# A change to a kernel

A Trainium2 kernel in raw Bass. Each change is traced through the code before it is run; then its result is given, and at the end why.

## The inputs

The reference program's inputs, by name, type and shape:

~~~text
x: float32 [1250, 512]
src: int32 [21250]
dst: int32 [21250]
edge_attr_128: float32 [21250, 128]
edge_attr_64: float32 [21250, 64]
L0_gnn_W_e: float32 [64, 512]
L0_gnn_b_e: float32 [512]
L0_gnn_W1: float32 [512, 1024]
L0_gnn_b1: float32 [1024]
L0_gnn_g1: float32 [1024]
L0_gnn_beta1: float32 [1024]
L0_gnn_W2: float32 [1024, 512]
L0_gnn_b2: float32 [512]
L0_gnn_g2: float32 [512]
L0_gnn_beta2: float32 [512]
L0_gnn_eps: float32 []
L1_gnn_W1: float32 [512, 640]
L1_gnn_b1: float32 [512]
L1_gnn_W2: float32 [512, 512]
L1_gnn_b2: float32 [512]
L1_gnn_W_ih: float32 [1536, 512]
L1_gnn_W_hh: float32 [1536, 512]
L1_gnn_b_ih: float32 [1536]
L1_gnn_b_hh: float32 [1536]
L1_gnn_gamma: float32 [512]
L1_gnn_beta: float32 [512]
L1_gnn_run_mean: float32 [512]
L1_gnn_run_var: float32 [512]
~~~

## The kernel

This version passes the check below. Parts that the changes do not touch are left out, as marked.

~~~python
from contextlib import ExitStack
import concourse.bass as bass
from concourse import mybir
F32 = mybir.dt.float32
F32R = mybir.dt.float32r
I32 = mybir.dt.int32
ALU = mybir.AluOpType
ACT = mybir.ActivationFunctionType
P = 128
N, E, D = 1250, 21250, 512
ED0, ED1 = 64, 128
H0 = 2 * D
EPS = 1e-5
KD = D // P
KH = H0 // P
GROUP = 12
TILES = -(-E // P)
GROUPS = -(-TILES // GROUP)
CHUNK = 4
CHUNKS = -(-TILES // CHUNK)
STEPS = -(-TILES // 2)
BLOCKS = -(-N // P)
RAW, ADD_BANKS, PLACE_BANKS, MSG, HOT, RING = 14, 2, 3, 6, 3, 3
SUM_LAG = 2
TURN_X = 3
BE_HI, BE_LO, WITH_BE = 64, 96, 97
COPY_AFTER, TURN_AFTER, ADD_AFTER = 0, 1, 1
FIN = 4
XB = 2
XQ = BLOCKS // XB
NODE_CHUNKS = [(0, 4 * P), (4 * P, 3 * P), (7 * P, N - 7 * P)]
LAST_PIECES = [(0, P), (P, 3 * P), (4 * P, 3 * P), (7 * P, N - 7 * P)]
AHEAD = 2
COLS = {}
for _name, _k in (("b1", KH), ("g1", KH), ("beta1", KH), ("b2", KD), ("g2", KD), ("beta2", KD),
                  ("b_ih", 3 * KD), ("b_hh", 3 * KD), ("gamma", KD), ("beta", KD),
                  ("run_mean", KD), ("run_var", KD), ("eps", 1)):
    COLS[_name] = (sum(w for _, w in COLS.values()), _k)
NCOLS = sum(w for _, w in COLS.values())
KB = 1024
def rows_in(block):
    return min(P, N - block * P)
def blocks_of(q):
    at, w = NODE_CHUNKS[q]
    return range(at // P, -(-(at + w) // P))
def gnn_program(nc, x, src, dst, attr0, attr1, W_e, b_e, W1, W2, V1h, V1e, v_b1, V2, v_b2, Wg, cols, out):
    with ExitStack() as ctx:
        base = -(-nc.sbuf_base // 64) * 64
        A0 = base + 10 * KB + KB // 2
        B0 = A0 + 64 * KB
        def at(name, shape, dt, offset):
            return nc.alloc_sbuf_tensor_at(name, shape, dt, offset=offset)
        def sem(name):
            return ctx.enter_context(nc.semaphore(name))
        def psum(name, shape):
            return ctx.enter_context(nc.psum_tensor(name, shape, F32))
        small = [base]
        def keep(name, width, dt=F32, parts=P):
            t = at(name, [parts, width], dt, small[0])
            small[0] += -(-width * 4 // 64) * 64
            assert small[0] <= A0, name
            return t
# ... lines 63 to 70 left out
        ones_r = keep("ones_r", 2, F32R)
        zero = keep("zero", 1)
# ... lines 73 to 80 left out
        base_sb = keep("base_sb", GROUPS)
        base_i = keep("base_i", GROUPS, I32)
        left_n = keep("left_n", 4)
        any_left = keep("any_left", 1, I32)
# ... lines 85 to 88 left out
        def vec(name, k=0):
            return col[:, COLS[name][0] + k:COLS[name][0] + k + 1]
        W1_hi = at("W1_hi", [P, KD, H0], F32R, A0)
        W1_lo = at("W1_lo", [P, KD, H0], F32R, A0 + 16 * KB)
        W2_hi = at("W2_hi", [P, KH, D], F32R, A0 + 32 * KB)
        W2_lo = at("W2_lo", [P, KH, D], F32R, A0 + 48 * KB)
        W1_raw = at("W1_raw", [P, KD, H0], F32, A0 + 16 * KB)
        W2_raw = at("W2_raw", [P, KH, D], F32, A0 + 48 * KB)
        x_in = at("x_in", [P, BLOCKS, D], F32, A0 + 32 * KB)
        iota_i = at("iota_i", [P, P], I32, B0 + 126 * KB)
        be_raw = at("be_raw", [WITH_BE, D], F32, B0 + 112 * KB)
        be_hi = at("be_hi", [WITH_BE, D], F32R, B0 + 114 * KB)
        be_lo = at("be_lo", [WITH_BE, D], F32, B0 + 116 * KB)
        agg = [at("agg0", [P, KD, N], F32, B0 + 20 * KB), at("agg1", [P, KD, N], F32, B0)]
        raw = [[at(f"raw{L}_{i}", [P, RAW // 2, D], F32, offset) for i, offset in enumerate(halves)]
               for L, halves in enumerate(((A0, B0), (B0 + 80 * KB, B0 + 108 * KB)))]
        attr = [at("attr0_sb", [P, RING, CHUNK * P], F32, B0 + 42 * KB),
                at("attr1_sb", [P, RING, CHUNK * P], F32, A0 + 20 * KB)]
        attr_hl = at("attr_hl", [P, RING, CHUNK * P], F32R, B0 + 48 * KB)
        attr_hi = at("attr_hi", [P, RING, CHUNK * P], F32R, B0 + 32 * KB)
        attr_lo = at("attr_lo", [P, RING, CHUNK * P], F32R, B0 + 20 * KB)
        msg_hi = [at("msg_hi0", [P, MSG, D], F32R, B0 + 68 * KB), at("msg_hi1", [P, MSG, D], F32R, A0 + 40 * KB)]
        msg_whole = at("msg_whole", [P, MSG, D], F32, B0 + 68 * KB)
        msg_lo = [at("msg_lo0", [P, MSG, D], F32R, B0 + 80 * KB), at("msg_lo1", [P, MSG, D], F32R, B0 + 96 * KB)]
        hot = [at("hot0", [P, HOT, CHUNK, P], F32R, B0 + 92 * KB), at("hot1", [P, HOT, CHUNK, P], F32R, A0 + 34 * KB)]
        sums = [at("sums0", [P, 2, D], F32, B0 + 54 * KB), at("sums1", [P, 2, D], F32, A0 + 52 * KB)]
        lf_msg = [at("lf_msg0", [P, D], F32, B0 + 60 * KB), at("lf_msg1", [P, D], F32, B0 + 38 * KB)]
        lf_hot = [at("lf_hot0", [P, P], F32, B0 + 18 * KB), at("lf_hot1", [P, P], F32, B0 + 94 * KB)]
        We_raw = at("We_raw", [P, D], F32, B0 + 62 * KB)
        attr_1 = at("attr_1", [WITH_BE, RING, CHUNK * P], F32R, B0 + 104 * KB)
        We_hi = at("We_hi", [WITH_BE, D], F32R, B0 + 64 * KB)
        We_lh = at("We_lh", [P, D], F32R, B0 + 66 * KB)
        V1e_sb = at("V1e_sb", [P, D], F32, A0 + 28 * KB)
        V1e_hi = at("V1e_hi", [P, D], F32R, A0 + 30 * KB)
        V1e_lo = at("V1e_lo", [P, D], F32R, A0 + 26 * KB)
        h_hi = at("h_hi", [P, KD, N], F32R, B0)
        h_lo = at("h_lo", [P, KD, N], F32R, B0 + 20 * KB)
        s_hi = at("s_hi", [P, KH, N], F32R, B0 + 40 * KB)
        s_lo = at("s_lo", [P, KH, N], F32R, B0 + 80 * KB)
        pre = at("pre", [P, 2, N], F32, B0 + 120 * KB)
        y_t = at("y_t", [P, KD, N], F32, B0)
        rows = at("rows", [P, BLOCKS, D], F32, A0)
        V1h_raw = at("V1h_raw", [P, KD, D], F32, A0 + 20 * KB)
        V1h_hi = at("V1h_hi", [P, KD, D], F32R, B0 + 20 * KB)
        V1h_lo = at("V1h_lo", [P, KD, D], F32R, B0 + 28 * KB)
        x1_hi = at("x1_hi", [P, KD, N], F32R, B0 + 40 * KB)
        x1_lo = at("x1_lo", [P, KD, N], F32R, B0 + 60 * KB)
        table_sb = at("table_sb", [P, 2, D], F32, A0 + 56 * KB)
        vb1_bc = at("vb1_bc", [P, D], F32, B0 + 36 * KB)
        lnx = at("lnx", [P, 2, D], F32, B0 + 96 * KB)
        V2_raw = at("V2_raw", [P, KD, D], F32, A0 + 56 * KB)
        V2_hi = at("V2_hi", [P, KD, D], F32R, B0 + 100 * KB)
        V2_lo = at("V2_lo", [P, KD, D], F32R, B0 + 108 * KB)
        r_hi = at("r_hi", [P, KD, N], F32R, B0 + 80 * KB)
        r_lo = at("r_lo", [P, KD, N], F32R, B0)
        deg_r = at("deg_r", [2, N], F32R, B0 + 128 * KB)
        v_b2_raw = at("v_b2_raw", [2, D], F32, B0 + 38 * KB)
        m_hi = at("m_hi", [P, KD, N], F32R, A0 + 32 * KB)
        m_lo = [at(f"m_lo{q}", [P, KD, w], F32R, offset)
                for q, ((_, w), offset) in enumerate(zip(NODE_CHUNKS, (B0 + 32 * KB, A0 + 52 * KB, A0 + 58 * KB)))]
        Wg_raw = at("Wg_raw", [P, 2 * KD * 3 * P], F32, A0 + 20 * KB)
        Wg_hi = [at("Wg_hi0", [P, 2, KD, 3, P], F32R, B0 + 20 * KB), at("Wg_hi1", [P, 2, KD, 3, P], F32R, B0 + 8 * KB)]
        Wg_lo = [at("Wg_lo0", [P, 2, KD, 3, P], F32R, B0 + 116 * KB), at("Wg_lo1", [P, 2, KD, 3, P], F32R, B0 + 80 * KB)]
        Wn_hi = at("Wn_hi", [P, KD, P], F32R, B0 + 100 * KB)
        Wn_lo = at("Wn_lo", [P, KD, P], F32R, B0 + 102 * KB)
        h_n0 = at("h_n0", [P, N], F32, A0 + 8 * KB)
        Wh_raw = at("Wh_raw", [P, KD * 3 * P], F32, B0 + 122 * KB)
        g_r = at("g_r", [P, 2, 512], F32, B0)
# ... lines 157 to 164 left out
        table_dram = nc.dram_tensor("table_dram", [N, D], F32).ap()
# ... lines 166 to 170 left out
        degree_bank = bank[7]
# ... lines 172 to 180 left out
        left_ready, left_counted, flag_ready = map(sem, ("left_ready", "left_counted", "flag_ready"))
        eps_ready, x_turned, agg_start, agg_zero = map(sem, ("eps_ready", "x_turned", "agg_start", "agg_zero"))
# ... lines 183 to 191 left out
        degree_added = sem("degree_added")
# ... lines 193 to 202 left out
        dve_step = sem("dve_step")
        (add_mm, added, relued, low, hot_ready, summed, window_copied, window_turned, window_added,
         attr_high, attr_split) = ([sem(f"{n}{L}") for L in range(2)] for n in (
             "add_mm", "added", "relued", "low", "hot_ready", "summed", "window_copied", "window_turned",
             "window_added", "attr_high", "attr_split"))
        placed, primed = ([sem(f"{n}{L}") for L in range(2)] for n in ("placed", "primed"))
# ... lines 209 to 213 left out
                "lf_summed", "lf_copied", "lf_turned", "lf_added"))
        attr_dram, attr_parts = [attr0, attr1], [ED0, ED1]
        left_value = any_left[0:1, 0:1]
        def wait(engine, semaphore, value):
            if not isinstance(value, int) or value > 0:
                engine.wait_ge(semaphore, value)
        def wait_gathered(engine, L, t):
            before = L * len(range(t % RAW, TILES, RAW))
            engine.wait_ge(gathered[t % RAW], (before + t // RAW + 1) * 16)
        def odd(t):
            return t % 2 == 1
        def rows_of(L, t):
            slot = t % RAW
            return raw[L][slot * 2 // RAW][:, slot % (RAW // 2), :]
        def whole(L, t):
            return L == 0 and t % 4 == 3
        def lows(L, tiles):
            return len([t for t in range(tiles) if not whole(L, t)])
        def step_tiles(j):
            return range(2 * j, min(TILES, 2 * j + 2))
        def edge_bank(t):
            i = t // 2
            return place_bank[i % PLACE_BANKS] if odd(t) else add_bank[i % ADD_BANKS]
        def last_step(g):
            return (min(TILES, (g + 1) * GROUP) - 1) // 2
        def chunk_tiles(c):
            return range(c * CHUNK, min(TILES, (c + 1) * CHUNK))
        def chunk_done(c):
            return chunk_tiles(c).stop
        def pieces(n):
            w = NODE_CHUNKS[n % 3][1]
            return [(0, w)] if n < 3 * KD - 1 else [(at, min(P, w - at)) for at in range(0, w, P)]
        def feature_major(b):
            return b[:, :].rearrange("p (k n) -> p k n", k=KD)
        block = ctx.enter_context(nc.Block())
        @block.sync
        def _(sp):
            def load_chunk(L, c):
                parts = attr_parts[L]
                wait(sp, attr_split[L], c - RING + 1)
                sp.dma_start(attr[L][0:parts, c % RING, :], attr_dram[L][:, c * CHUNK * P:(c + 1) * CHUNK * P]
                             ).then_inc(attr_in[L][c % RING], 16)
            def load_leftover_attr(L):
                sp.wait_ge(flag_ready, 1)
                left = sp.value_load(left_value, min_val=0, max_val=1)
                with sp.If(left > 0):
                    with sp.Fori(0, TILES) as t:
                        sp.wait_ge(lf_free[L], t + 1)
                        sp.dma_start(attr[L][0:attr_parts[L], 0, 0:P],
                                     attr_dram[L][:, bass.ds(t * P, P)]).then_inc(lf_attr_in[L], 16)
                    sp.wait_ge(agg_done[L], 1)
# ... lines 265 to 321 left out
        def _(pool):
            def in_register(name, value):
                pool.reg_mov(counts[name], pool.to_reg(value))
                return counts[name]
            counts = {name: pool.alloc_register(f"count_{name}") for name in ("one", "other")}
            def wait_table(L):
                if L == 0:
                    pool.wait_ge(src_in, 16)
                else:
                    for i in range(2):
                        pool.wait_ge(table_out[i], 16 * (BLOCKS // 2))
            def gather(L, t):
                if L == 1:
                    wait_table(1)
                elif t == 2:
                    pool.wait_ge(attr_in[0][0], 16)
                if t >= RAW and odd(t):
                    pool.wait_ge(placed[L], (t - RAW) // 2 + 1)
                elif t >= RAW:
                    pool.wait_ge(low[L], lows(L, t - RAW + 1))
                pool.indirect_dma_start(rows_of(L, t), None, tables[L],
                                        bass.IndirectOffsetOnAxis(ap=src_sb[:, t:t + 1], axis=0)
                                        ).then_inc(gathered[t % RAW], 16)
            def gather_leftover(L):
                pool.wait_ge(flag_ready, 1)
                left = pool.value_load(left_value, min_val=0, max_val=1)
                with pool.If(left > 0):
                    with pool.Fori(0, TILES) as t:
                        pool.wait_ge(lf_free[L], t + 1)
                        nc.gpsimd.tensor_copy(lf_idx[:, :], src_sb[:, bass.ds(t, 1)]).then_inc(lf_idx_ready[L], 1)
                        copied = in_register("one", t + 1)
                        wait_table(L)
                        pool.wait_ge(lf_idx_ready[L], copied)
                        pool.indirect_dma_start(rows_of(L, RAW // 2), None, tables[L],
                                                bass.IndirectOffsetOnAxis(ap=lf_idx[:, :], axis=0)
                                                ).then_inc(lf_gathered[L], 16)
            def rstd(n, slot):
                pool.wait_ge(var_ready, n)
                nc.gpsimd.tensor_tensor(moments[:, slot * 4 + 2:slot * 4 + 3], moments[:, slot * 4 + 1:slot * 4 + 2],
                                        minus_half[:, 0:1], ALU.pow).then_inc(rstd_ready, 1)
            nc.gpsimd.iota(iota_i[:, :], [[1, P]], base=0, channel_multiplier=0).then_inc(pool_consts, 1)
            nc.gpsimd.memset(minus_half[:, :], -0.5).then_inc(pool_consts, 1)
            nc.gpsimd.memset(ones[:, :], 1.0).then_inc(pool_consts, 1)
            nc.gpsimd.memset(zero[:, :], 0.0).then_inc(pool_consts, 1)
            nc.gpsimd.memset(ident[:, :], 0.0).then_inc(pool_consts, 1)
            pool.wait_ge(pool_consts, 5)
            nc.gpsimd.affine_select(out=ident[:, :], in_=ident[:, :], compare_op=ALU.not_equal, fill=1.0, base=0,
                                    pattern=[[-1, P]], channel_multiplier=1).then_inc(pool_consts, 1)
            pool.wait_ge(src_in, 16)
            n = 0
            for L in range(2):
                for t in range(TILES):
                    gather(L, t)
                gather_leftover(L)
                if L == 0:
                    for c in range(KH + KD):
                        n += 1
                        rstd(n, c % 2)
                else:
                    n += 1
                    pool.wait_ge(var_ready, n)
                    nc.gpsimd.tensor_tensor(bn_scale[:, :], bn_scale[:, :], minus_half[:, :],
                                            ALU.pow).then_inc(rstd_ready, 1)
                for b in range(BLOCKS):
                    n += 1
                    rstd(n, b % 2)
        @block.tensor
        def _(pe):
            def product(acc, terms, start=True, stop=True):
                passes = [(a, b) for a_hi, a_lo, b_hi, b_lo in terms for a, b in ((a_hi, b_hi), (a_hi, b_lo), (a_lo, b_hi))]
                for i, (a, b) in enumerate(passes):
                    mm = nc.tensor.matmul(acc, a, b, start=start and i == 0,
                                          stop=stop and i == len(passes) - 1)
                return mm
            def keep_busy(turns):
                for _ in range(turns):
                    nc.tensor.transpose(bank[3][:, 0:P], ident[:, :], ident[:, :])
            def edge_product(L, t):
                i, c, ks = t // 2, t // CHUNK, slice(t % CHUNK * P, (t % CHUNK + 1) * P)
# ... lines 401 to 404 left out
                else:
                    wait(pe, added[L], i - ADD_BANKS + 1)
                if L == 0:
                    passes = [(attr_1[:, c % RING, ks], We_hi[:, :]), (attr_hl[:, c % RING, ks], We_lh[:, :])]
# ... lines 409 to 411 left out
                for n, (features, W) in enumerate(passes):
                    mm = nc.tensor.matmul(edge_bank(t), features, W, start=n == 0 and not odd(t),
                                          stop=n == len(passes) - 1, skip_group_check=odd(t))
                mm.then_inc(add_mm[L], 1)
            def prime(L):
                anything = (We_hi[0:1, :], x1_hi[0:1, 0, 0:D])[L]
                for b in place_bank:
                    mm = nc.tensor.matmul(b, ones_row[:, :], anything, start=True, stop=True)
                mm.then_inc(primed[L], 1)
                if L == 0:
                    keep_busy(12)
            def sum_product(L, t):
                g, c = t // GROUP, t // CHUNK
                start, stop = t % GROUP == 0, t % GROUP == GROUP - 1 or t == TILES - 1
                if whole(L, t):
                    pe.wait_ge(relued[L], t + 1)
                else:
                    pe.wait_ge(low[L], lows(L, t + 1))
                if t % CHUNK == 0:
                    pe.wait_ge(hot_ready[L], c + 1)
                if start:
                    wait(pe, window_added[L], g - 1)
                acc, h = sum_bank[g % 2], hot[L][:, c % HOT, t % CHUNK, :]
                if whole(L, t):
                    mm = nc.tensor.matmul(acc, h.bitcast(F32), msg_whole[:, t % MSG, :], start=start, stop=stop)
                else:
                    nc.tensor.matmul(acc, h, msg_hi[L][:, t % MSG, :], start=start, stop=False)
                    mm = nc.tensor.matmul(acc, h, msg_lo[L][:, t % MSG, :], start=False, stop=stop)
                if L == 1 and t == chunk_tiles(c).stop - 1:
                    mm = degrees(c)
                mm.then_inc(summed[L], 1)
            def degrees(c):
                tiles = chunk_tiles(c)
                g = tiles.start // GROUP
                if tiles.start % GROUP == 0:
                    wait(pe, degree_added, g)
                for t in tiles:
                    stop = t % GROUP == GROUP - 1 or t == TILES - 1
                    mm = nc.tensor.matmul(degree_bank[0:2, 0:P], ones_r[:, :], hot[1][:, c % HOT, t % CHUNK, :],
                                          start=t % GROUP == 0, stop=stop)
                return mm
            def turn_window(L, g):
                pe.wait_ge(window_copied[L], g + 1)
                for k in range(KD):
                    tr = nc.tensor.transpose(sum_bank[g % 2][:, k * P:(k + 1) * P], sums[L][:, g % 2, k * P:(k + 1) * P],
                                             ident[:, :])
                tr.then_inc(window_turned[L], 1)
            def turn_x(b):
                pe.wait_ge(x_in_done[b // XB], 16)
                if b == 0:
                    pe.wait_ge(base_copied, 1)
                else:
                    pe.wait_ge(agg_start, b)
                for k in range(KD):
                    tr = nc.tensor.transpose(start_bank[:, k * P:(k + 1) * P], x_in[:, b, k * P:(k + 1) * P], ident[:, :])
                tr.then_inc(x_turned, 1)
            def edges(L):
                prime(L)
                if L == 1:
                    pe.wait_ge(h_n_out, 3)
                for j in range(STEPS + SUM_LAG + TURN_AFTER):
                    if j < STEPS:
                        for t in step_tiles(j):
                            edge_product(L, t)
                    if L == 0 and j == TURN_X + BLOCKS + 1:
                        pe.wait_ge(left_ready, 1)
                        pe.wait_ge(agg_start, BLOCKS)
                        nc.tensor.matmul(misc[0:1, 16:17], left_n[:, 0:1], ones[:, 0:1], start=True,
                                         stop=True).then_inc(left_counted, 1)
                    if 0 <= j - SUM_LAG < STEPS:
                        for t in step_tiles(j - SUM_LAG):
                            sum_product(L, t)
                    if L == 0 and 0 <= j - TURN_X < BLOCKS:
                        turn_x(j - TURN_X)
                    for g in range(GROUPS):
                        if last_step(g) + SUM_LAG + TURN_AFTER == j:
                            turn_window(L, g)
            def leftover(L):
                pe.wait_ge(flag_ready, 1)
                left = pe.value_load(left_value, min_val=0, max_val=1)
                with pe.If(left > 0):
                    K, W = attr_parts[L], (We_raw, V1e_sb)[L]
                    with pe.Fori(0, TILES) as t:
# ... lines 495 to 497 left out
                        if L == 0:
                            mm = nc.tensor.matmul(lf_bank[:, :], ones[BE_HI:BE_HI + 1, :], be_raw[BE_HI:BE_HI + 1, :],
                                                  start=False, stop=True)
                        mm.then_inc(lf_mm[L], 1)
                        for b in range(BLOCKS):
                            pe.wait_ge(lf_hot_ready[L], t * BLOCKS + b + 1)
                            mm = nc.tensor.matmul(sum_bank[0][:, :], lf_hot[L][:, :], lf_msg[L][:, :], start=True, stop=True)
                            if L == 1:
                                mm = nc.tensor.matmul(degree_bank[0:2, 0:P], ones[:, 0:2], lf_hot[L][:, :], start=True, stop=True)
                            mm.then_inc(lf_summed[L], 1)
                            pe.wait_ge(lf_copied[L], t * BLOCKS + b + 1)
                            for k in range(KD):
# ... lines 510 to 512 left out
                    pe.wait_ge(agg_done[L], 1)
            def first_product(L, q, acc, terms, start):
                for k, term in enumerate(terms):
                    pe.wait_ge(agg_low[L], q * KD + k + 1)
                    mm = product(acc, [term], start=start and k == 0, stop=k == len(terms) - 1)
                return mm
# ... lines 519 to 529 left out
            for W_hi, W_lo, X_hi, X_lo, K, M in ((W1_hi, W1_lo, h_hi, h_lo, KD, KH), (W2_hi, W2_lo, s_hi, s_lo, KH, KD)):
                def terms(m, q, chunks):
                    ms, (a, w) = slice(m * P, (m + 1) * P), NODE_CHUNKS[q]
                    return [(W_hi[:, k, ms], W_lo[:, k, ms], X_hi[:, k, a:a + w], X_lo[:, k, a:a + w]) for k in chunks]
# ... lines 534 to 542 left out
                for i, (m, q) in enumerate(each):
# ... lines 544 to 548 left out
                    if K == KD and m == 0:
                        first_product(0, q, acc, terms(m, q, range(K)), True).then_inc(mlp_mm, 1)
                    elif i < early:
                        product(acc, terms(m, q, [K - 2, K - 1]), start=False).then_inc(mlp_mm, 1)
                    else:
                        product(acc, terms(m, q, range(K))).then_inc(mlp_mm, 1)
                    n += 1
            def add_back(t, k):
                return nc.tensor.matmul(bank[t][:, k * P:(k + 1) * P], y_t[:, k, t * P:(t + 1) * P], ident[:, :],
                                        start=False, stop=True)
# ... lines 559 to 583 left out
            for t in range(BLOCKS + 3):
# ... lines 585 to 601 left out
                if b >= 0:
# ... lines 603 to 605 left out
                    if b >= 2:
                        pe.wait_ge(table_ready, b - 1)
                    acc, nodes = bank[4 + b % 2][0:r, :], slice(b * P, b * P + r)
                    pe.wait_ge(x1_high, b + 1)
                    for k in range(KD):
                        nc.tensor.matmul(acc, x1_hi[:, k, nodes], V1h_hi[:, k, :], start=k == 0, stop=False)
                        nc.tensor.matmul(acc, x1_hi[:, k, nodes], V1h_lo[:, k, :], start=False, stop=False)
                    pe.wait_ge(x1_low, b + 1)
                    for k in range(KD):
                        mm = nc.tensor.matmul(acc, x1_lo[:, k, nodes], V1h_hi[:, k, :], start=False, stop=k == KD - 1)
                    mm.then_inc(table_mm, 1)
            pe.wait_ge(table_ready, BLOCKS)
            pe.wait_ge(wn_split, 1)
            for q, (a, w) in enumerate(NODE_CHUNKS):
                product(h_n_bank[q][:, 0:w],
                        [(Wn_hi[:, k, :], Wn_lo[:, k, :], x1_hi[:, k, a:a + w], x1_lo[:, k, a:a + w]) for k in range(KD)]
                        ).then_inc(h_n_mm, 1)
            pe.wait_ge(v1e_split, 1)
            edges(1)
            leftover(1)
            def gate(m, q, source, g):
                a, w = NODE_CHUNKS[q]
                X_hi = (m_hi, x1_hi)[source][:, :, a:a + w]
                X_lo = m_lo[q][:, :, :] if source == 0 else x1_lo[:, :, a:a + w]
                return [(Wg_hi[m % 2][:, source, k, g, :], Wg_lo[m % 2][:, source, k, g, :],
                         X_hi[:, k, :], X_lo[:, k, :]) for k in range(KD)]
            pe.wait_ge(low[1], TILES)
            pe.wait_ge(wh_split, 1)
            w = NODE_CHUNKS[0][1]
            product(bank[0][:, 0:w], gate(0, 0, 1, 0), stop=False)
            product(bank[3][:, 0:w], gate(0, 0, 1, 1), stop=False)
            n = 0
            for m in range(KD):
                ms = slice(m * P, (m + 1) * P)
                pe.wait_ge(v2_split, m + 1)
                for q, (a, w) in enumerate(NODE_CHUNKS):
                    if m == 0:
                        pe.wait_ge(vb2_split, 1)
                    if n >= 3:
                        pe.wait_ge(m_low, n - 2)
                    acc = bank[4 + n % 3][:, 0:w]
                    nc.tensor.matmul(acc, v_b2_hl[:, ms], deg_r[:, a:a + w], start=True, stop=False)
                    terms = [(V2_hi[:, k, ms], V2_lo[:, k, ms], r_hi[:, k, a:a + w], r_lo[:, k, a:a + w]) for k in range(KD)]
                    mm = first_product(1, q, acc, terms, False) if m == 0 else product(acc, terms, start=False)
                    mm.then_inc(m_mm, 1)
                    n += 1
            def turn_back(blocks):
                for b in blocks:
                    r = rows_in(b)
                    if b >= 8:
                        pe.wait_ge(fin_ready, b - 3)
                    for k in range(KD):
                        tr = nc.tensor.transpose(last_bank[b][0:r, k * P:(k + 1) * P], bn_t[:, k, b * P:b * P + r], ident[:, :])
                    tr.then_inc(fin_turned, 1)
            n = 0
# ... lines 661 to 699 left out
        def _(act):
            def copy(to, of):
                return nc.scalar.activation(to, of, ACT.Copy)
            def copy_window(L, g):
                act.wait_ge(summed[L], min(TILES, (g + 1) * GROUP))
                if g >= 2:
                    act.wait_ge(window_turned[L], g - 1)
                copy(sums[L][:, g % 2, :], sum_bank[g % 2]).then_inc(window_copied[L], 1)
            def high_features(L, c):
                act.wait_ge(attr_in[L][c % RING], (c // RING + 1) * 16)
                if c >= RING:
                    act.wait_ge(add_mm[L], chunk_done(c - RING))
                parts = attr_parts[L]
                copy((attr_hl, attr_hi)[L][0:parts, c % RING, :], attr[L][0:parts, c % RING, :]).then_inc(attr_high[L], 1)
                if L == 0:
                    copy(attr_1[0:ED0, c % RING, :], attr[0][0:ED0, c % RING, :]).then_inc(attr_high[0], 1)
            def place(L, t):
                i = t // 2
                wait_gathered(act, L, t)
                if i == 0:
                    act.wait_ge(primed[L], 1)
                elif i >= PLACE_BANKS:
                    last = t - 2 * PLACE_BANKS
                    if whole(L, last):
                        act.wait_ge(relued[L], last + 1)
                    else:
                        act.wait_ge(low[L], lows(L, last + 1))
                copy(edge_bank(t), rows_of(L, t)).then_inc(placed[L], 1)
            def message_high(L, t):
                if odd(t):
                    act.wait_ge(add_mm[L], t + 1)
                else:
                    act.wait_ge(added[L], t // 2 + 1)
                wait(act, summed[L], t - MSG + 1)
                to = msg_whole if whole(L, t) else msg_hi[L]
                nc.scalar.activation(to[:, t % MSG, :], edge_bank(t) if odd(t) else rows_of(L, t),
                                     ACT.Relu).then_inc(relued[L], 1)
            def start_sums(b):
                r = rows_in(b)
                act.wait_ge(x_turned, b + 1)
                if b == 0:
                    act.wait_ge(eps_ready, 1)
                nc.scalar.activation(agg[0][:, :, b * P:b * P + r], feature_major(start_bank)[:, :, 0:r], ACT.Identity,
                                     scale=one_eps[:, 0:1]).then_inc(agg_start, 1)
            def edges(L):
                if L == 1:
                    act.wait_ge(table_mm, BLOCKS)
                for c in range(2):
                    high_features(L, c)
                if L == 1:
                    for q, (a, w) in enumerate(NODE_CHUNKS):
                        act.wait_ge(h_n_mm, q + 1)
                        copy(h_n0[:, a:a + w], h_n_bank[q][:, 0:w]).then_inc(h_n_out, 1)
                place(L, 1)
                for j in range(STEPS + SUM_LAG + COPY_AFTER):
                    if 0 < j <= STEPS and 2 * j - 1 < TILES:
                        message_high(L, 2 * j - 1)
                    if 2 * j + 3 < TILES:
                        place(L, 2 * j + 3)
                    if 2 * j < TILES:
                        message_high(L, 2 * j)
                    if L == 0 and 0 <= j - TURN_X < BLOCKS:
                        start_sums(j - TURN_X)
                    if odd(j) and 2 <= (j + 3) // 2 < CHUNKS:
                        high_features(L, (j + 3) // 2)
                    for g in range(GROUPS):
                        if last_step(g) + SUM_LAG + COPY_AFTER == j:
                            copy_window(L, g)
            def high_of_sums(L, hi):
                act.wait_ge(agg_done[L], 1)
                for a, w in NODE_CHUNKS:
                    for k in range(KD):
                        copy(hi[:, k, a:a + w], agg[L][:, k, a:a + w]).then_inc(agg_high[L], 1)
            act.dma_start(dst_i[:, :], dst).then_inc(dst_in, 16)
            for h in range(2):
# ... lines 775 to 779 left out
            def silu(c):
                act.wait_ge(bn_ready, c + 1)
                if c == KH + KD - 1:
                    act.wait_ge(mlp_out, 3 * (KH + KD))
                to = pre[:, c % 2, :] if c < KH else y_t[:, c - KH, :]
                at4 = 4 * (c % 2)
                for a, w in LAST_PIECES if c == KH + KD - 1 else [(0, N)]:
                    nc.scalar.activation(to[:, a:a + w], pre[:, c % 2, a:a + w], ACT.Silu, scale=moments[:, at4 + 2:at4 + 3],
                                         bias=moments[:, at4 + 3:at4 + 4]).then_inc(silu_done, 1)
            n = 0
            for c in range(KH + KD):
                if c == KH:
                    silu(c - 1)
                for q, (a, w) in enumerate(NODE_CHUNKS):
                    act.wait_ge(mlp_mm, n + 1)
                    if c == KH + KD - 1:
                        act.wait_ge(last_stats, q + 1)
                    if c >= 2 and q == 0:
                        act.wait_ge(s_split, min(c - 1, KH))
                        act.wait_ge(silu_done, c - 1)
                    nc.scalar.activation(pre[:, c % 2, a:a + w], bank[2 + n % 6][:, 0:w], ACT.Identity,
                                         bias=vec("b1", c) if c < KH else vec("b2", c - KH)).then_inc(mlp_out, 1)
                    n += 1
                    if q == 0 and c not in (0, KH):
                        silu(c - 1)
            silu(KH + KD - 1)
            for b in range(BLOCKS):
                r = rows_in(b)
                act.wait_ge(x1_turned, b + 1)
                copy(x1_hi[:, :, b * P:b * P + r], feature_major(bank[2 + b % 2])[:, :, 0:r]).then_inc(x1_high, 1)
                if b == BLOCKS - 3:
                    act.wait_ge(back_turned, BLOCKS)
                if b >= BLOCKS - 3:
                    for k in range(KD)[b - (BLOCKS - 3):][:1 if b < BLOCKS - 1 else None]:
                        copy(agg[1][:, k, :], zero[:, :].broadcast_to([P, N])).then_inc(agg_zero, 1)
            copy(deg_r[:, :], zero[0:2, :].broadcast_to([2, N])).then_inc(agg_zero, 1)
            edges(1)
            high_of_sums(1, r_hi)
            n = 0
            for m in range(KD):
                for a, w in NODE_CHUNKS:
                    act.wait_ge(m_mm, n + 1)
                    copy(m_hi[:, m, a:a + w], bank[4 + n % 3][:, 0:w]).then_inc(m_high, 1)
                    n += 1
            act.wait_ge(gate_bias_ready, 1)
            def last_norm(blocks):
                for b in blocks:
                    r, at4 = rows_in(b), 4 * (b % 2)
                    act.wait_ge(fin_bias, b + 1)
                    if b >= FIN:
                        act.wait_ge(fin_out[b % FIN], 16 * (b // FIN))
                    nc.scalar.activation(fin[0:r, b % FIN, :], last_bank[b][0:r, :], ACT.Identity,
                                         scale=moments[0:r, at4 + 2:at4 + 3],
                                         bias=moments[0:r, at4 + 3:at4 + 4]).then_inc(fin_ready, 1)
# ... lines 834 to 858 left out
        def _(dve):
            steps = [0]
            def link(ins):
                steps[0] += 1
                ins.then_inc(dve_step, 1)
                dve.wait_ge(dve_step, steps[0])
            def low_part(to, value, high):
                return nc.vector.tensor_tensor(to, value, high.bitcast(F32), ALU.subtract)
            def split(hi, lo, raw):
                link(nc.vector.tensor_copy(hi, raw))
                return low_part(lo, raw, hi)
            def count_left():
                link(nc.vector.tensor_scalar(dst_left[:, :], in_window[:, :], 0.0, None, ALU.is_lt))
                link(nc.vector.scalar_tensor_tensor(dst_left[:, :], in_window[:, :], float(P - 1), dst_left[:, :],
                                                    ALU.is_gt, ALU.add))
                link(nc.vector.scalar_tensor_tensor(dst_left[:, :], dst_f[:, :], 0.0, dst_left[:, :], ALU.is_ge, ALU.mult))
                link(nc.vector.tensor_reduce(left_n[:, 0:1], dst_left[:, :], mybir.AxisListType.X, ALU.add))
                link(nc.vector.scalar_tensor_tensor(dst_left[:, :], dst_f[:, :], 1.0, dst_left[:, :], ALU.add, ALU.mult))
                link(nc.vector.tensor_scalar(dst_left[:, :], dst_left[:, :], -1.0, None, ALU.add))
                nc.vector.nop().then_inc(left_ready, 1)
            def left_flag():
                dve.wait_ge(left_counted, 1)
                nc.vector.tensor_scalar(any_left[0:1, :], misc[0:1, 16:17], 0.0, None, ALU.is_gt).then_inc(flag_ready, 1)
            dve.wait_ge(dst_in, 16)
            nc.vector.tensor_copy(dst_f[:, :], dst_i[:, :]).then_inc(dst_ready, 1)
# ... lines 884 to 901 left out
            dve.wait_ge(base_ready, 1)
            nc.vector.tensor_scalar(base_sb[:, :], misc[:, 0:GROUPS], float(N - P), None, ALU.min).then_inc(base_copied, 1)
            dve.wait_ge(base_copied, 1)
            for g in range(GROUPS):
# ... lines 906 to 909 left out
            def low_features(L, c):
                dve.wait_ge(attr_high[L], (c + 1) * (2, 1)[L])
                s = c % RING
                if L == 0:
                    i = low_part(attr_hl[ED0:P, s, :], attr[0][0:ED0, s, :], attr_hl[0:ED0, s, :])
                else:
                    i = low_part(attr_lo[:, s, :], attr[1][:, s, :], attr_hi[:, s, :])
                i.then_inc(attr_split[L], 1)
            def one_hots(L, c):
                if c >= HOT:
                    dve.wait_ge(summed[L], chunk_done(c - HOT))
                tiles = chunk_tiles(c)
                nodes = iota_f[:, :].unsqueeze(1).broadcast_to([P, len(tiles), P])
                own = in_window[:, tiles.start:tiles.stop].unsqueeze(2).broadcast_to([P, len(tiles), P])
                nc.vector.tensor_tensor(hot[L][:, c % HOT, 0:len(tiles), :], nodes, own, ALU.is_equal).then_inc(hot_ready[L], 1)
            def low_message(L, t):
                dve.wait_ge(relued[L], t + 1)
                nc.vector.scalar_tensor_tensor(msg_lo[L][:, t % MSG, :], edge_bank(t) if odd(t) else rows_of(L, t), 0.0,
                                               msg_hi[L][:, t % MSG, :].bitcast(F32), ALU.max,
                                               ALU.subtract).then_inc(low[L], 1)
            def add_product(L, t):
                wait_gathered(dve, L, t)
                dve.wait_ge(add_mm[L], t + 1)
                nc.vector.tensor_tensor(rows_of(L, t), edge_bank(t), rows_of(L, t),
                                        ALU.add).then_inc(added[L], 1)
            def add_window(L, g):
                first_node = dve.value_load(base_i[0:1, g:g + 1], min_val=0, max_val=N - P)
                if g == 0 and L == 0:
                    dve.wait_ge(agg_start, BLOCKS)
                elif g == 0:
                    dve.wait_ge(agg_zero, KD + 1)
                dve.wait_ge(window_turned[L], g + 1)
                if g:
                    dve.wait_ge(window_added[L], g)
                here = agg[L][:, :, bass.ds(first_node, P)]
                nc.vector.tensor_tensor(here, feature_major(sum_bank[g % 2]), here, ALU.add).then_inc(window_added[L], 1)
                if L == 1:
                    if g:
                        dve.wait_ge(degree_added, g)
                    here = deg_r[:, bass.ds(first_node, P)]
                    nc.vector.tensor_tensor(here, degree_bank[0:2, 0:P], here.bitcast(F32), ALU.add).then_inc(degree_added, 1)
            def add_step(L, g):
                step = last_step(g) + SUM_LAG + ADD_AFTER
                return max(step, TURN_X + BLOCKS) if L == 0 and g == 0 else step
            W1_FIRST = 2
            def split_w1(m):
                ms = slice(m * P, (m + 1) * P)
                split(W1_hi[:, :, ms], W1_lo[:, :, ms], W1_raw[:, :, ms]).then_inc(w1_split, 1)
            def split_w2(k):
                split(W2_hi[:, k, :], W2_lo[:, k, :], W2_raw[:, k, :]).then_inc(w2_split, 1)
            def split_v2(m):
                ms = slice(m * P, (m + 1) * P)
                split(V2_hi[:, :, ms], V2_lo[:, :, ms], V2_raw[:, :, ms]).then_inc(v2_split, 1)
            def split_wh():
                dve.wait_ge(wh_in, 16)
                wh = [t[:, 1, :, :, :].rearrange("p k g n -> p (k g n)") for t in (Wg_hi[0], Wg_lo[0])]
                split(*wh, Wh_raw[:, :]).then_inc(wh_split, 1)
            def edges(L):
                if L == 1:
                    split_wh()
                for c in range(2):
                    low_features(L, c)
                one_hots(L, 0)
                for j in range(STEPS + SUM_LAG + ADD_AFTER + 1):
                    if j < STEPS:
                        add_product(L, 2 * j)
                    for t in (2 * j - 2, 2 * j - 1):
                        if 0 <= t < TILES and not whole(L, t):
                            low_message(L, t)
                    if not odd(j) and 2 <= (j + 2) // 2 < CHUNKS:
                        low_features(L, (j + 2) // 2)
                    if odd(j) and (j + 1) // 2 < CHUNKS:
                        one_hots(L, (j + 1) // 2)
                    if L == 0 and j == 6:
                        count_left()
                    if L == 0 and j == TURN_X + BLOCKS + 3:
                        left_flag()
                    for g in range(GROUPS):
                        if add_step(L, g) == j:
                            add_window(L, g)
                    if L == 0 and j == STEPS:
                        dve.wait_ge(w1_in, 16 * KD)
                        for m in range(W1_FIRST):
                            split_w1(m)
                leftover(L)
            def leftover(L):
                dve.wait_ge(flag_ready, 1)
                left = dve.value_load(left_value, min_val=0, max_val=1)
                with dve.If(left > 0):
                    dve.wait_ge(window_added[L], GROUPS)
                    if L == 1:
                        dve.wait_ge(degree_added, GROUPS)
                    nc.vector.nop().then_inc(lf_free[L], 1)
                    with dve.Fori(0, TILES) as t:
# ... lines 1004 to 1027 left out
                        nc.vector.nop().then_inc(lf_free[L], 1)
                dve.wait_ge(window_added[L], GROUPS)
                if L == 1:
                    dve.wait_ge(degree_added, GROUPS)
                nc.vector.nop().then_inc(agg_done[L], 1)
            def low_of_sums(L, hi, lo):
                for q, (a, w) in enumerate(NODE_CHUNKS):
                    for k in range(KD):
                        dve.wait_ge(agg_high[L], q * KD + k + 1)
                        low_part(lo[:, k, a:a + w], agg[L][:, k, a:a + w], hi[:, k, a:a + w]).then_inc(agg_low[L], 1)
            def add_stats(slot, parts, q, value):
                at = slot * 18 + q * 6
                return nc.vector.bn_stats(stats[0:parts, at:at + 6], value)
            def variance(slot, parts, n):
                link(nc.vector.bn_aggr(moments[0:parts, slot * 4:slot * 4 + 2], stats[0:parts, slot * 18:slot * 18 + 6 * n]))
                at4 = slot * 4 + 1
                nc.vector.tensor_scalar(moments[0:parts, at4:at4 + 1], moments[0:parts, at4:at4 + 1], EPS, None,
                                        ALU.add).then_inc(var_ready, 1)
# ... lines 1046 to 1048 left out
            def rstd_now():
                rstds[0] += 1
                dve.wait_ge(rstd_ready, rstds[0])
            def node_stats(c, q):
                a, w = NODE_CHUNKS[q]
                if c == KH + KD - 1:
                    dve.wait_ge(mlp_mm, 3 * c + q + 1)
                    return add_stats(c % 2, P, q, bank[2 + (3 * c + q) % 6][:, 0:w]).then_inc(last_stats, 1)
                dve.wait_ge(mlp_out, 3 * c + q + 1)
                return add_stats(c % 2, P, q, pre[:, c % 2, a:a + w])
            def split_hidden(c):
                dve.wait_ge(silu_done, c + 1)
                split(s_hi[:, c, :], s_lo[:, c, :], pre[:, c % 2, :]).then_inc(s_split, 1)
            for c in range(KH + KD):
                for q in range(3):
# ... lines 1064 to 1094 left out
                if c == KH + 1:
# ... lines 1096 to 1101 left out
                    nc.vector.scalar_tensor_tensor(v_b2_hl[:, :], v_b2_hl[:, :].bitcast(F32), ident[0:2, 0:1], v_b2_raw[:, :],
                                                   ALU.mult, ALU.add).then_inc(vb2_split, 1)
            def normalize(to, value, parts, slot):
                rstd_now()
                return nc.vector.tensor_scalar(to, value, moments[0:parts, slot * 4:slot * 4 + 1],
                                               moments[0:parts, slot * 4 + 2:slot * 4 + 3], ALU.subtract, ALU.mult)
# ... lines 1108 to 1152 left out
            def split_gates(m):
                dve.wait_ge(wg_in, 16 * (m + 1))
                parts = 1 if m == 0 else 2
                flat = (t[:, 0:parts, :, :, :].rearrange("p a k g n -> p (a k g n)") for t in (Wg_hi[m % 2], Wg_lo[m % 2]))
                split(*flat, Wg_raw[:, 0:parts * KD * 3 * P]).then_inc(wg_split, 1)
# ... lines 1158 to 1176 left out
                def last_bias(b):
                    r, at4 = rows_in(b), 4 * (b % 2)
                    rstd_now()
                    nc.vector.scalar_tensor_tensor(moments[0:r, at4 + 3:at4 + 4], moments[0:r, at4:at4 + 1], -1.0,
                                                   moments[0:r, at4 + 2:at4 + 3], ALU.mult, ALU.mult).then_inc(fin_bias, 1)
# ... lines 1182 to 1221 left out
def kernel(**inputs):
# ... lines 1223 to 1226 left out
    def by_tile(index, fill, tiles=TILES):
        full = np.full(tiles * P, fill, index.dtype)
        full[:E] = index
        return full.reshape(tiles, P).T
    def turned(attr):
        full = np.zeros((attr.shape[1], (TILES + CHUNK) * P), attr.dtype)
        full[:, :E] = attr.T
        return full
# ... lines 1235 to 1261 left out
    args = [nc.dram_tensor(k, v.shape, mybir.dt.from_np(v.dtype), kind="ExternalInput").ap() for k, v in arrays.items()]
    args.append(nc.dram_tensor("out", (N, D), F32, kind="ExternalOutput").ap())
# ... lines 1264 to 1267 left out
~~~

## The check

Each version is built for the chip and then run in the instruction-level simulator with its race detector on. The run must end, and the outputs must be finite and agree with the reference within bounds. A version can fail by a data race, a semaphore race, a deadlock, NaN or inf, wrong values, a read of memory that it has not written, or a refusal by the build. The simulator fills memory that was never written with NaN and refuses most reads of bytes that still belong to an earlier tile.

## Change 1, to the kernel above

~~~diff
--- before.py
+++ after.py
@@ -23,6 +23,8 @@
 RAW, ADD_BANKS, PLACE_BANKS, MSG, HOT, RING = 14, 2, 3, 6, 3, 3
 SUM_LAG = 2
 TURN_X = 3
+DEGREES_FROM = 3
+WHOLE = 4, 8
 BE_HI, BE_LO, WITH_BE = 64, 96, 97
 COPY_AFTER, TURN_AFTER, ADD_AFTER = 0, 1, 1
 FIN = 4
@@ -108,7 +110,7 @@
         attr_hi = at("attr_hi", [P, RING, CHUNK * P], F32R, B0 + 32 * KB)
         attr_lo = at("attr_lo", [P, RING, CHUNK * P], F32R, B0 + 20 * KB)
         msg_hi = [at("msg_hi0", [P, MSG, D], F32R, B0 + 68 * KB), at("msg_hi1", [P, MSG, D], F32R, A0 + 40 * KB)]
-        msg_whole = at("msg_whole", [P, MSG, D], F32, B0 + 68 * KB)
+        msg_whole = [at("msg_whole0", [P, MSG, D], F32, B0 + 68 * KB), at("msg_whole1", [P, MSG, D], F32, A0 + 40 * KB)]
         msg_lo = [at("msg_lo0", [P, MSG, D], F32R, B0 + 80 * KB), at("msg_lo1", [P, MSG, D], F32R, B0 + 96 * KB)]
         hot = [at("hot0", [P, HOT, CHUNK, P], F32R, B0 + 92 * KB), at("hot1", [P, HOT, CHUNK, P], F32R, A0 + 34 * KB)]
         sums = [at("sums0", [P, 2, D], F32, B0 + 54 * KB), at("sums1", [P, 2, D], F32, A0 + 52 * KB)]
@@ -124,8 +126,8 @@
         h_hi = at("h_hi", [P, KD, N], F32R, B0)
         h_lo = at("h_lo", [P, KD, N], F32R, B0 + 20 * KB)
         s_hi = at("s_hi", [P, KH, N], F32R, B0 + 40 * KB)
-        s_lo = at("s_lo", [P, KH, N], F32R, B0 + 80 * KB)
-        pre = at("pre", [P, 2, N], F32, B0 + 120 * KB)
+        s_lo = at("s_lo", [P, KH, N], F32R, B0 + 40 * KB + 4 * KH * N)
+        pre = at("pre", [P, 2, N], F32, B0 + 40 * KB + 8 * KH * N)
         y_t = at("y_t", [P, KD, N], F32, B0)
         rows = at("rows", [P, BLOCKS, D], F32, A0)
         V1h_raw = at("V1h_raw", [P, KD, D], F32, A0 + 20 * KB)
@@ -226,7 +228,7 @@
             slot = t % RAW
             return raw[L][slot * 2 // RAW][:, slot % (RAW // 2), :]
         def whole(L, t):
-            return L == 0 and t % 4 == 3
+            return t % WHOLE[L] == WHOLE[L] - 1
         def lows(L, tiles):
             return len([t for t in range(tiles) if not whole(L, t)])
         def step_tiles(j):
@@ -243,6 +245,10 @@
         def pieces(n):
             w = NODE_CHUNKS[n % 3][1]
             return [(0, w)] if n < 3 * KD - 1 else [(at, min(P, w - at)) for at in range(0, w, P)]
+        def counts_degrees(L, g):
+            return (g >= DEGREES_FROM) == (L == 0)
+        def degrees_ahead(L, g):
+            return g - DEGREES_FROM if L == 0 else GROUPS - DEGREES_FROM + g
         def feature_major(b):
             return b[:, :].rearrange("p (k n) -> p k n", k=KD)
         block = ctx.enter_context(nc.Block())
@@ -367,6 +373,7 @@
             pool.wait_ge(pool_consts, 5)
             nc.gpsimd.affine_select(out=ident[:, :], in_=ident[:, :], compare_op=ALU.not_equal, fill=1.0, base=0,
                                     pattern=[[-1, P]], channel_multiplier=1).then_inc(pool_consts, 1)
+            nc.gpsimd.memset(deg_r[:, :].bitcast(F32), 0.0).then_inc(agg_zero, 1)
             pool.wait_ge(src_in, 16)
             n = 0
             for L in range(2):
@@ -433,21 +440,23 @@
                     wait(pe, window_added[L], g - 1)
                 acc, h = sum_bank[g % 2], hot[L][:, c % HOT, t % CHUNK, :]
                 if whole(L, t):
-                    mm = nc.tensor.matmul(acc, h.bitcast(F32), msg_whole[:, t % MSG, :], start=start, stop=stop)
+                    mm = nc.tensor.matmul(acc, h.bitcast(F32), msg_whole[L][:, t % MSG, :], start=start, stop=stop)
                 else:
                     nc.tensor.matmul(acc, h, msg_hi[L][:, t % MSG, :], start=start, stop=False)
                     mm = nc.tensor.matmul(acc, h, msg_lo[L][:, t % MSG, :], start=False, stop=stop)
-                if L == 1 and t == chunk_tiles(c).stop - 1:
-                    mm = degrees(c)
+                if counts_degrees(L, g) and t == chunk_tiles(c).stop - 1:
+                    mm = degrees(L, c)
                 mm.then_inc(summed[L], 1)
-            def degrees(c):
+            def degrees(L, c):
                 tiles = chunk_tiles(c)
                 g = tiles.start // GROUP
                 if tiles.start % GROUP == 0:
-                    wait(pe, degree_added, g)
+                    if L == 0 and g == DEGREES_FROM:
+                        pe.wait_ge(flag_ready, 1)
+                    wait(pe, degree_added, degrees_ahead(L, g))
                 for t in tiles:
                     stop = t % GROUP == GROUP - 1 or t == TILES - 1
-                    mm = nc.tensor.matmul(degree_bank[0:2, 0:P], ones_r[:, :], hot[1][:, c % HOT, t % CHUNK, :],
+                    mm = nc.tensor.matmul(degree_bank[0:2, 0:P], ones_r[:, :], hot[L][:, c % HOT, t % CHUNK, :],
                                           start=t % GROUP == 0, stop=stop)
                 return mm
             def turn_window(L, g):
@@ -731,7 +740,7 @@
                 else:
                     act.wait_ge(added[L], t // 2 + 1)
                 wait(act, summed[L], t - MSG + 1)
-                to = msg_whole if whole(L, t) else msg_hi[L]
+                to = msg_whole[L] if whole(L, t) else msg_hi[L]
                 nc.scalar.activation(to[:, t % MSG, :], edge_bank(t) if odd(t) else rows_of(L, t),
                                      ACT.Relu).then_inc(relued[L], 1)
             def start_sums(b):
@@ -812,7 +821,6 @@
                 if b >= BLOCKS - 3:
                     for k in range(KD)[b - (BLOCKS - 3):][:1 if b < BLOCKS - 1 else None]:
                         copy(agg[1][:, k, :], zero[:, :].broadcast_to([P, N])).then_inc(agg_zero, 1)
-            copy(deg_r[:, :], zero[0:2, :].broadcast_to([2, N])).then_inc(agg_zero, 1)
             edges(1)
             high_of_sums(1, r_hi)
             n = 0
@@ -943,9 +951,11 @@
                     dve.wait_ge(window_added[L], g)
                 here = agg[L][:, :, bass.ds(first_node, P)]
                 nc.vector.tensor_tensor(here, feature_major(sum_bank[g % 2]), here, ALU.add).then_inc(window_added[L], 1)
-                if L == 1:
-                    if g:
-                        dve.wait_ge(degree_added, g)
+                if counts_degrees(L, g):
+                    if L == 0 and g == DEGREES_FROM:
+                        dve.wait_ge(agg_zero, 1)
+                    else:
+                        dve.wait_ge(degree_added, degrees_ahead(L, g))
                     here = deg_r[:, bass.ds(first_node, P)]
                     nc.vector.tensor_tensor(here, degree_bank[0:2, 0:P], here.bitcast(F32), ALU.add).then_inc(degree_added, 1)
             def add_step(L, g):
~~~

### Trace

1. The hunks, in order.
 - Constants: `DEGREES_FROM = 3` and `WHOLE = 4, 8`.
 - `msg_whole` becomes two buffers. The second is F32 at A0+40 KB, the same bytes as `msg_hi1`.
 - `s_lo` and `pre` move to B0+40 KB+4*KH*N and B0+40 KB+8*KH*N.
 - `whole(L, t)` now depends on `WHOLE[L]`, so layer 1 also has whole tiles.
 - Two helpers are added, `counts_degrees` and `degrees_ahead`.
 - Pool gains a memset of `deg_r` with an increment of `agg_zero`.
 - `sum_product` and `degrees` use `msg_whole[L]` and `hot[L]`, with the degree waits shifted and a wait on `flag_ready`.
 - `message_high` chooses `msg_whole[L]`.
 - ACT loses its copy of zero into `deg_r`.
 - `add_window` adds degrees for the groups that `counts_degrees` selects.

2. Sizes. TILES = ceil(21250/128) = 167, GROUPS = 14, CHUNKS = 42, STEPS = 84, BLOCKS = 10, KD = 4, KH = 8.

3. Moved buffers, in bytes from B0. `s_hi` is 40960 to 80960, `s_lo` 80960 to 120960, `pre` 120960 to 130960. `deg_r` starts at 131072 and takes 5000 bytes, so `pre` stops 112 bytes short. The old `pre`, 122880 to 132880, would have destroyed a `deg_r` kept through the MLP. Does the move hit something else alive?
 - `be_lo` ends at 118 KB = 120832, below `pre`.
 - `x1_lo` runs from 61440 to 81440 and now overlaps the first 480 bytes of `s_lo`. It already overlapped `s_hi`, which the same product reads. x1 needs the whole normalised y, so those reads are over before it.
 - `msg_hi0` ends at 81920 and belongs to the finished edge phase.
 Allocations on the left-out lines 157 to 164 cannot be compared. The printed ones leave `deg_r` alone.

4. The zeroing of `deg_r`. Pool does `memset(deg_r[:, :].bitcast(F32), 0.0).then_inc(agg_zero, 1)`, an SBUF operand, which Pool may write. The first read is by DVE at L = 0, g = 3, behind `dve.wait_ge(agg_zero, 1)`. Could ACT's `agg_zero` increments meet that wait instead? They come in the x1 loop behind `x1_turned`, and x1 depends on `agg_done[0]`, which DVE raises after all of layer 0's windows. Only Pool's increment can precede. At L = 1, g = 0 the wait is KD + 1 = 5. ACT gives 4 (k = 0 at b = 7, k = 1 at b = 8, k = 2 and 3 at b = 9) and Pool 1, so the sum is met.

5. Degree counts.
 - L = 0 takes g = 3 to 13, eleven groups. L = 1 takes g = 0 to 2.
 - PE: g = 3 has `degrees_ahead` 0, which `wait` skips. g = 4 waits for 1, g = 13 for 10.
 - Layer 1 waits for 11, 12 and 13.
 - DVE waits for the same numbers before each add, and the total is 14 = GROUPS, as the wait before `agg_done[1]` requires.

6. Could the degree wait stall layer 0? For group g the first degree matmuls follow t = 12g+3, at PE j = 6g+3. The previous group's add is at DVE j = 6g+2 and needs PE's `turn_window` at j = 6g+2, which is earlier. For g = 3, PE waits for `flag_ready` at t = 39, j = 21. DVE sets it at j = 3+10+3 = 16 after `left_counted`, which PE issues at j = 14. No cycle there. The flag also shows that the misc count has been read. PE had waited for `agg_start` BLOCKS at j = 14, so the start bank has been evacuated whether or not it shares bank 7 (its definition is left out).

7. Does DVE read the degree bank after the last degree matmul? `mm = degrees(L, c)` makes the last degree matmul carry `summed`. ACT's `copy_window` waits for `summed`, PE's turn waits for that copy, and DVE waits for `window_turned`. The chain covers it. The hot slot is rewritten only after `summed` reaches `chunk_done(c - HOT)`, which also includes the degree reads. The last chunk, 41, has tiles 164 to 166, and `one_hots` writes those three.

8. Whole tiles in layer 1: t = 7, 15, and so on, all odd. Take t = 7. ACT writes `msg_whole[1]` slot 1 after `summed[1]` reaches 2, so tile 1's matmuls are over. PE waits for `relued[1]` >= 8 and multiplies F32 by F32 through `h.bitcast(F32)`, both operands plain fp32. DVE skips `low_message` for it. `place` for t = 13 has last = 7 and takes its `relued` branch. An even `gather` waits for `lows(1, t - 13)`, which counts with the new `whole`. These all go by the new `whole` and agree.

9. Are there waits on `low[1]` that do not go through `lows`? After `leftover(1)` PE has `pe.wait_ge(low[1], TILES)`, which the diff leaves as it was. It needs 167. The increments of `low[1]` come from `low_message(1, t)`, called only `if 0 <= t < TILES and not whole(L, t)`. Layer 1's whole tiles are 7, 15, ..., 159, which is (159 − 7)/8 + 1 = 20 tiles (167 is outside the range). So `low[1]` ends at 167 − 20 = 147. Before the change `whole(1, t)` was always false and the total was exactly 167.

10. Can anything supply the missing 20? The leftover path uses its own semaphores (`lf_mm`, `lf_summed`, `lf_free`) in the printed lines and lies inside an If on a flag. No printed line other than `low_message` increments `low`. PE therefore stays at this wait. The gate products and the `m_mm` products never issue, ACT stays at `act.wait_ge(m_mm, n + 1)` with n = 0, and the outputs never come. The Trainium skill's debugging page lists an unsatisfiable semaphore wait first among the causes of a hang at kernel level.

11. Remaining place: removal of ACT's `copy(deg_r...)`. It held no wait of its own, and `edges(1)` follows with its own `table_mm` wait. Nothing is lost.

12. Weighing. The memory moves, the degree counts and the `agg_zero` count all close on printed lines. The wait for 167 on a semaphore that reaches only 147 is certain on every schedule, after layer 1's edges. Some risk remains that a hidden allocation or a builder rule on the F32 memset reports something earlier, but no printed line shows it. The forecast is a hang on TensorE at `pe.wait_ge(low[1], TILES)`.

Verdict before the run: it deadlocks (chance of passing: 3 in 100).

### Result

The version deadlocked.

~~~text
DeadlockException: Deadlock detected!
simulate(): machine quiescent with 40 timeline(s) still parked — deadlock:
  core 0 I-12292: parked on SemWait { wait: SyncWait { sync_type: semaphore, id: 167, ant_name: Some("m_high"), wait_mode: sem_ge_imm, wait_value: Some(1), wait_reg: None }, receive_overhead_ns: 7 }
  core 0 I-2240: parked on SemWait { wait: SyncWait { sync_type: semaphore, id: 136, ant_name: Some("var_ready"), wait_mode: sem_ge_imm, wait_value: Some(23), wait_reg: None }, receive_overhead_ns: 35 }
[cut]
~~~

## Trying a fix

Step 9 found this. The message, cut after two of 40 timelines, shows `m_high` waiting for 1 and `var_ready` for 23 (12 + 10 + 1, Pool's batch-norm wait), both downstream of PE's `pe.wait_ge(low[1], TILES)`: 167 wanted, 147 given. The wait must use `lows`; other printed waits do.

~~~diff
--- before.py
+++ after.py
@@ -639,5 +639,5 @@
                 return [(Wg_hi[m % 2][:, source, k, g, :], Wg_lo[m % 2][:, source, k, g, :],
                          X_hi[:, k, :], X_lo[:, k, :]) for k in range(KD)]
-            pe.wait_ge(low[1], TILES)
+            pe.wait_ge(low[1], lows(1, TILES))
             pe.wait_ge(wh_split, 1)
             w = NODE_CHUNKS[0][1]
~~~

The wait asks for 147, which `low_message` supplies. It still covers the edge banks: tile 166's low part follows `relued[1]` at 167, so ACT has also read the last whole tile, 159. The risks are a `low[1]` total in the left-out lines, layer 1's numerics, and DVE's last layer-0 degree add, which has no wait before `agg_done[0]` though the MLP reuses bank 7. The first run got past layer 0, so the last of these weighs little. Chance of passing: 86 in 100.

The patched version passed the check.

The pass confirms that 147 is reachable and that nothing behind the wait failed in the simulator; the patched version was not run on a chip. The patch cures the fault: `lows(1, TILES)` asks for every low part that layer 1 produces. It gives up no part of the change and adds no order. The race detector accepted bank 7's reuse after the last layer 0 degree add. The printed lines show no other wait to mend.

## Why change 1 failed

The rule comes from the code: a wait must ask for a count that the semaphore's increments can reach. Before the change `whole` was false for every tile of layer 1, so `TILES` and `lows(1, TILES)` were the same number and the literal total was exact. A chip would hang as well, since the Trainium skill's page on debugging hangs names unsatisfiable semaphore waits as a cause; not run.

The trace in hindsight. The forecast was right. Steps 9 and 10 decided it and hold: the count in step 9, and in step 10 the absence of another source for it and the stop of ACT behind TensorE. The pass of the patched version agrees in the simulator with the closures of steps 3 to 8 on the moved buffers, `agg_zero`, the degree counts and the whole tiles, though it tests none of them alone. Step 12's doubt about a refusal of the F32 memset by the build had already gone with the first run, which was built and reached `simulate()`. Step 3's allocations and step 6's start bank rested partly on left-out lines.

To carry over. When a change makes some iterations skip an increment, search every wait on that semaphore, including those outside the edited functions that use a total such as `TILES`, and recount what it can reach.
